# Quantised cross-attention, selective-scan (Mamba) layer and quantised feed-forward on a residual

A Trainium2 kernel in raw Bass, and a series of changes to it. Each change is traced through the code, then its result is given.

The kernel keeps the residual `xres` in SBUF and runs three phases over it: `xattn`, `mamba` and `ffn`, each a block with one instruction queue per engine. In `mamba` a group is 256 tokens and has 32 slots; while `group(g)` scans, multiplies and sums states, `prepare(g + 1, s)` builds the next group's normalised input, x and z tiles and step sizes. The tensor engine turns rows into `psT`, the scalar engine copies them to `xnT`, and the x and z projections rotate through the four banks of `psP`; `psO` receives the output projection, which the vector engine adds to `xres`. The first and last groups are unrolled and the middle ones run in a hardware loop, two per turn. Within the groups, order between engines comes from counted semaphores whose wait values are computed from the group, slot and tile numbers.

## The inputs

The reference program's inputs, by name, type and shape:

~~~text
x: float32 [32, 64, 512]
ctx_2048: float32 [32, 256, 512]
L0_xattn_wq: float32 [512, 512]
L0_xattn_bq: float32 [512]
L0_xattn_wkv: float32 [1024, 512]
L0_xattn_bkv: float32 [1024]
L0_xattn_wp: float32 [512, 512]
L0_xattn_bp: float32 [512]
L0_attn_norm_w: float32 [512]
L0_attn_in_proj_w: float32 [2048, 512]
L0_attn_conv_w: float32 [1024, 1, 4]
L0_attn_conv_b: float32 [1024]
L0_attn_x_proj_w: float32 [33, 1024]
L0_attn_dt_w: float32 [1024, 1]
L0_attn_dt_b: float32 [1024]
L0_attn_A_log: float32 [1024, 16]
L0_attn_D_param: float32 [1024]
L0_attn_out_proj_w: float32 [512, 1024]
L0_ffn_w1: float32 [2048, 512]
L0_ffn_g1: float32 [512]
L0_ffn_w2: float32 [2048, 512]
L0_ffn_g2: float32 [512]
L0_ffn_w3: float32 [512, 2048]
L0_ffn_g3: float32 [2048]
~~~

## The kernel

This version passes the check below. Parts that the changes do not touch are left out, as marked.

~~~python
from contextlib import ExitStack
import concourse.bass as bass
from concourse import mybir
F32 = mybir.dt.float32
BF16 = mybir.dt.bfloat16
F32R = mybir.dt.float32r
ALU = mybir.AluOpType
ACT = mybir.ActivationFunctionType
AX = mybir.AxisListType
P = 128
D = 512
B, L, LC = 32, 64, 256
NT = B * L
H, DH = 16, 32
DI = 1024
NS = 16
KC = 4
F = 2048
DC = D // P
U = NT // P
BU = P // L
CU = BU * LC
BLK = BU * DC
ROUND = 1.5 * 2.0 ** 23
class Chain:
    def __init__(self, eng, sem):
        self.eng, self.sem, self.base, self.n = eng, sem, 0, 0
    def link(self, ins):
        self.n += 1
        ins.then_inc(self.sem, 1)
        self.eng.wait_ge(self.sem, self.base + self.n)
    def enter(self, i, per):
        self.before, self.per = self.base + self.n, per
        self.base, self.n = self.before + i * per, 0
    def leave(self, turns):
        assert self.n == self.per, (self.n, self.per)
        self.base, self.n = self.before + turns * self.per, 0
def next_place(nc):
    return -(-nc.sbuf_base // 32) * 32
def constants(nc, ctx):
    c = {}
    c["ident"] = ctx.enter_context(nc.sbuf_tensor("ident", [P, P], F32))
    c["identb"] = ctx.enter_context(nc.sbuf_tensor("identb", [P, P], BF16))
    c["ones"] = ctx.enter_context(nc.sbuf_tensor("ones", [P, P], F32))
    c["mhalf"] = ctx.enter_context(nc.sbuf_tensor("mhalf", [P, 32], F32))
    c["rounder"] = ctx.enter_context(nc.sbuf_tensor("rounder", [P, 2], F32))
    zeroed = ctx.enter_context(nc.semaphore("zeroed"))
    made = ctx.enter_context(nc.semaphore("made"))
# ... lines 49 to 60 left out
        def _(dve):
            dve.wait_ge(made, 1)
            dve.tensor_copy(c["identb"][:], c["ident"][:])
    return c
def xattn(nc, io, c, xres, statsout, w):
    with ExitStack() as ctx:
        def sb(name, shape, dt=F32):
            return ctx.enter_context(nc.sbuf_tensor(name, shape, dt))
        def sem(name):
            return ctx.enter_context(nc.semaphore(name))
        def at(name, shape, offset):
            return nc.alloc_sbuf_tensor_at(name, shape, F32, offset=offset)[:]
        WKV_BYTES = DC * 2 * D * 4
# ... lines 74 to 113 left out
        psK = ctx.enter_context(nc.psum_tensor("psK", [P, 2, 512], F32))
        psS = ctx.enter_context(nc.psum_tensor("psS", [P, 2, 512], F32))
        psT = ctx.enter_context(nc.psum_tensor("psT", [P, 512], F32))
        psO = ctx.enter_context(nc.psum_tensor("psO", [P, 2, 512], F32))
        psM = ctx.enter_context(nc.psum_tensor("psM", [P, 512], F32))
# ... lines 119 to 138 left out
        SETUP_TURNS = 2 * DC + 1
        AHEAD = 2
        block = ctx.enter_context(nc.Block())
        @block.sync
        def _(sp):
            xs = io["x"].rearrange("(u p) d -> p u d", p=P)
            wkv = io["wkvT"].rearrange("(c p) k -> p c k", p=P)
            def load_first(p):
                sp.dma_start(ctx_raw[p], io["ctxT"][p]).then_inc(ctx_in[p], 16)
            load_first(0)
            sp.dma_start(wkv_raw[:, :, 0:D], wkv[:, :, 0:D]).then_inc(wk_in, 16)
            sp.dma_start(cols[:], io["qk_bias"]).then_inc(cols_in, 16)
            for n, name in enumerate(("wq", "wp")):
                sp.dma_start(wnat[n], io[name].rearrange("(c p) k -> p c k", p=P)).then_inc(wnat_in, 16)
            sp.dma_start(wkv_raw[:, :, D:2 * D], wkv[:, :, D:2 * D]).then_inc(wv_in, 16)
# ... lines 154 to 160 left out
            def load(u, p):
                sp.wait_ge(kv_done, (u - 1) * BLK)
                sp.dma_start(ctx_raw[p], io["ctxT"][bass.ds(u, 1)].rearrange("a p c t -> (a p) c t")).then_inc(ctx_in[p], 16)
# ... lines 164 to 169 left out
        def _(pool):
# ... lines 171 to 186 left out
            def spread_q(u, p, second):
                pool.wait_ge(ctx_split, min(u + 2, U) if type(u) is int else u + 2)
                pool.wait_ge(qT_made, u + 1)
                if second:
# ... lines 191 to 210 left out
        def _(dve):
# ... lines 212 to 214 left out
            def split_wkv(n):
                dve.wait_ge(wkv_hi_made, n + 1)
                part = slice(n * D, n * D + D)
                dve.tensor_tensor(wkv_lo[:, :, part].bitcast(F32R), wkv_raw[:, :, part], wkv_hi[:, :, part],
                                  ALU.subtract).then_inc(wkv_split, 1)
# ... lines 220 to 225 left out
            for n in range(2):
                for k in range(DC):
                    w = wnat[n][:, k, :]
                    link(dve.tensor_scalar(w, w, winv[:, n, k:k + 1], ROUND, ALU.mult, ALU.add))
                link(dve.tensor_scalar(wnat[n], wnat[n], ROUND + 127.0, ROUND - 127.0, ALU.min, ALU.max))
                dve.tensor_scalar(wint[n][:], wnat[n], ROUND, None, ALU.subtract).then_inc(wint_made, 1)
                if n == 0:
# ... lines 233 to 254 left out
            def quantise(row, scratch_max, s, inv, out):
# ... lines 256 to 258 left out
                link(dve.tensor_scalar(row[:], row[:], inv[:, 0:1], ROUND, ALU.mult, ALU.add))
                link(dve.tensor_scalar(row[:], row[:], ROUND + 127.0, ROUND - 127.0, ALU.min, ALU.max))
                return dve.tensor_scalar(out[:], row[:], ROUND, None, ALU.subtract)
            def prepare(u, first=False):
                link(dve.tensor_scalar(xn[:], xres[:, bass.ds(u, 1), :].rearrange("p a d -> p (a d)"),
                                       mv[:, bass.ds(u, 1), 0], rstd[:, bass.ds(u, 1)], ALU.subtract, ALU.mult))
                quantise(xn, xmax, sx, isx, xint).then_inc(xint_made, 1)
                if not first:
                    dve.wait_ge(sx_spread, u)
                dve.tensor_scalar(sdiag[:], c["ident"][:], sx[:, 0:1], None, ALU.mult).then_inc(sdiag_made, 1)
# ... lines 269 to 278 left out
            def maxima(u, i):
                dve.wait_ge(s_done, u * BLK + i + 1)
                if not (type(u) is int and u * BLK + i < 2):
                    dve.wait_ge(exp_made, u * BLK + i - 1)
                dve.tensor_reduce(nmax[:, i % 2, :], psS[:, i % 2, :].rearrange("p (h k) -> p h k", h=2), AX.X,
                                  ALU.max, negate=True).then_inc(max_made, 1)
# ... lines 285 to 297 left out
            def normalise(u):
                dve.wait_ge(on_made, 2 * u + 2)
                link(dve.tensor_tensor(on[:], on[:], bvB[:], ALU.add))
                quantise(on, omax, so, iso, oint).then_inc(oint_made, 1)
            def residual(u):
                dve.wait_ge(out_done, u + 1)
                dve.scalar_tensor_tensor(proj[:], psM[:], so[:, 0:1], swpB[:], ALU.mult, ALU.mult).then_inc(out_read, 1)
                dve.wait_ge(out_read, u + 1 + 1)
                link(dve.tensor_tensor(proj[:], proj[:], bpB[:], ALU.add))
                xu = xres[:, bass.ds(u, 1), :].rearrange("p a d -> p (a d)")
                link(dve.tensor_tensor(xu, xu, proj[:], ALU.add))
                dve.sem_inc(dve_turns, 1)
                dve.bn_stats(statsout[:, bass.ds(u, 1), :].rearrange("p a d -> p (a d)"), xu)
            def unit(u, before=True, after=True):
                for i in range(BLK):
                    if i < BLK - 1:
# ... lines 314 to 316 left out
                    if i == 0 and after:
                        prepare(u + 1)
                    if i == 0 and before:
                        evacuate(u - 1, 1)
                    if i == 1 and before:
                        normalise(u - 1)
                    if i == 4:
                        evacuate(u, 0)
                    if i == 5 and after:
                        queries(u + 1)
                    if i == 7 and before:
                        residual(u - 1)
            prepare(0, True)
            queries(0, True)
            statistics(range(4, U))
            maxima(0, 0)
            unit(0, before=False)
            dve.wait_ge(rstd_made, 2)
            with dve.Fori(0, U // 2 - 1) as i:
# ... lines 336 to 341 left out
            normalise(U - 1)
            residual(U - 1)
        @block.scalar
        def _(act):
            def wkv_high(n):
                act.wait_ge((wk_in, wv_in)[n], 16)
                part = slice(n * D, n * D + D)
                act.copy(wkv_hi[:, :, part].bitcast(F32R), wkv_raw[:, :, part]).then_inc(wkv_hi_made, 1)
            def weights_out(n, k):
                act.wait_ge(w_turned, n * DC + k + 1)
                act.copy(wT[n][:, :, k * P:(k + 1) * P], psMb).then_inc(wT_made, 1)
# ... lines 353 to 361 left out
            def xintT_out(u):
                act.wait_ge(xint_turned, u + 1)
                act.copy(xintT[:], psMb).then_inc(xintT_made, 1)
            def sx_out(u, first=False):
                act.wait_ge(sx_spread, u + 1)
                if not first:
                    act.wait_ge(qT_made, u)
                act.copy(sxB[:], psM[:, 0:P]).then_inc(sxB_made, 1)
            def ointT_out(u):
                act.wait_ge(oint_turned, u + 1)
                act.copy(ointT[:], psMb).then_inc(ointT_made, 1)
# ... lines 373 to 381 left out
            def probT_out(u, i):
                n = u * BLK + i
                act.wait_ge(p_turned, n + 1)
                if not (type(n) is int and n < 2):
                    act.wait_ge(o_done, n - 1)
                act.copy(probT[:, i % 2].rearrange("p k t -> p (k t)"), psT[:]).then_inc(probT_made, 1)
            def unit(u, p, before=True, after=True):
                for i in range(BLK):
                    if i < BLK - 1:
# ... lines 391 to 396 left out
                    if i == 1 and after:
                        xintT_out(u + 1)
                    if i == 2 and before:
                        ointT_out(u - 1)
                    if i == 3 and after:
# ... lines 402 to 417 left out
            exps(0, 0)
            unit(0, 0, before=False)
            with act.Fori(0, U // 2 - 1) as i:
                for p in range(2):
# ... lines 422 to 425 left out
        def _(pe):
# ... lines 427 to 434 left out
            def spread_swp():
                pe.wait_ge(wT_made, 2 * DC)
                pe.wait_ge(wsc_made, 3)
                pe.matmul(psM[:], c["ones"][:], xn[:], start=True, stop=True).then_inc(w_turned, 1)
                pe.wait_ge(wT_made, SETUP_TURNS)
# ... lines 440 to 448 left out
            def spread_sx(u, after_oint):
                pe.wait_ge(sdiag_made, u + 1)
                pe.wait_ge(xintT_made, u + 1)
                if after_oint:
                    pe.wait_ge(ointT_made, u - 1)
                pe.matmul(psM[:, 0:P], c["ones"][:], sdiag[:], start=True, stop=True).then_inc(sx_spread, 1)
# ... lines 455 to 461 left out
            def project_kv(u, k, p, first=False):
# ... lines 463 to 468 left out
                parts = ((wkv_hi, ctx_hi[p]), (wkv_lo, ctx_hi[p]), (wkv_hi, ctx_lo[p]))
                for n, (w, t) in enumerate(parts):
                    for m in range(DC):
                        if k < DC:
# ... lines 473 to 516 left out
            def turn_o(u):
                pe.wait_ge(oint_made, u + 1)
                for m in range(DC):
                    ins = pe.transpose(psMb[:, m, :], oint[:, m * P:(m + 1) * P], c["identb"][:])
                ins.then_inc(oint_turned, 1)
            def project_o(u):
                pe.wait_ge(ointT_made, u + 1)
                for m in range(DC):
                    ins = pe.matmul(psM[:], ointT[:, m, :], wT[1][:, m, :], start=(m == 0), stop=(m == DC - 1))
                ins.then_inc(out_done, 1)
            def unit(u, p, before=True, after=True):
                zero = type(u) is int and u == 0
                for i in range(BLK):
                    if i < BLK - 1:
                        scores(u, i + 1, p)
                    elif after:
                        scores(u + 1, 0, 1 - p)
                    if after and not (zero and i < AHEAD):
                        project_kv(u + 1, i, 1 - p)
                    turn_p(u, i)
                    if i:
                        values(u, i - 1, p, first=zero)
                    elif before:
                        values(u - 1, BLK - 1, 1 - p)
                    if i == 1 and after:
                        turn_x(u + 1)
                    if i == 2 and before:
                        if after:
                            pe.wait_ge(xintT_made, u + 2)
# ... lines 546 to 548 left out
                    if i == 3 and after:
                        spread_sx(u + 1, before)
                    if i == 4 and after:
                        project_q(u + 1)
                    if i == 6 and before:
                        if after:
                            pe.wait_ge(qT_made, u + 2)
                        project_o(u - 1)
            for k in range(DC):
                project_kv(0, k, 0, True)
            for k in range(DC):
                for n in range(2 * k, 2 * k + 2):
                    turn_weights(n // DC, n % DC)
                project_kv(0, DC + k, 0, True)
            spread_swp()
            turn_x(0, True)
            spread_sx(0, False)
            project_q(0)
            for k in range(AHEAD):
                project_kv(1, k, 1)
            scores(0, 0, 0)
            unit(0, 0, before=False)
            with pe.Fori(0, U // 2 - 1) as i:
                for p in range(2):
                    unit(2 * i + 1 + p, 1 - p)
            unit(U - 1, 1, after=False)
            values(U - 1, BLK - 1, 1)
            pe.wait_ge(out_read, U - 1 + 1)
            turn_o(U - 1)
            project_o(U - 1)
TG = 2 * P
BG = TG // L
NG = NT // TG
EC = DI // P
NQ = 4
SLOTS = EC * NS // NQ
XSLOT = [7, 8, 9, 10, 11, 12, 14, 15]
ZSLOT = [13, 16, 17, 19, 22, 24, 28, 31]
TSLOT = [2, 3]
SSLOT = 21
DSLOT = 26
LAG = 2
EARLY = 4
HALF = [slice(0, EARLY), slice(EARLY, EC)]
TILES = [t[1:] for t in sorted([(t, "x", k) for k, t in enumerate(XSLOT)] + [(t, "z", k) for k, t in enumerate(ZSLOT)])]
PLACE = {tile: n % 4 for n, tile in enumerate(TILES)}
BEFORE = {tile: (TILES[n - 4], n < 4) for n, tile in enumerate(TILES)}
def mamba_tensors(nc, ctx):
    def sb(name, shape, dt=F32):
        return ctx.enter_context(nc.sbuf_tensor(name, shape, dt))
    w = {
        "win_at": next_place(nc), "win": sb("winT", [P, DC, 2 * DI]), "wout": sb("woutT", [P, EC, D]), "xproj": sb("xprojT", [P, EC, 2 * NS + 1]),
        "alog": sb("alog", [P, EC, NS]), "vec": sb("vec", [P, DC + EC * (KC + 4)]),
    }
    w["in"] = ctx.enter_context(nc.semaphore("mamba_weights_in"))
    return w
def load_win(sp, io, w):
    sp.dma_start(w["win"][:], io["win"].rearrange("(c p) k -> p c k", p=P)).then_inc(w["in"], 16)
def load_mamba(sp, io, w):
    for name in ("wout", "xproj"):
        sp.dma_start(w[name][:], io[name].rearrange("(c p) k -> p c k", p=P)).then_inc(w["in"], 16)
    sp.dma_start(w["alog"][:], io["alog"].rearrange("(c p) k -> p c k", p=P)).then_inc(w["in"], 16)
    sp.dma_start(w["vec"][:], io["vec"]).then_inc(w["in"], 16)
def mamba(nc, io, c, xres, statsin, statsout, w):
    with ExitStack() as ctx:
        def sb(name, shape, dt=F32):
            return ctx.enter_context(nc.sbuf_tensor(name, shape, dt))
        def sem(name):
            return ctx.enter_context(nc.semaphore(name))
        vec = w["vec"]
        normw = vec[:, 0:DC]
# ... lines 620 to 638 left out
        ssm = nc.dram_tensor("ssm_rows", (2 * NS + 1, TG), F32, kind="Internal").ap()
        psY = ctx.enter_context(nc.psum_tensor("psY", [P, 2, 512], F32))
        psP = ctx.enter_context(nc.psum_tensor("psP", [P, 4, 512], F32))
        psT = ctx.enter_context(nc.psum_tensor("psT2", [P, 512], F32))
        psX = psT
        psO = ctx.enter_context(nc.psum_tensor("psO2", [P, 512], F32))
# ... lines 645 to 647 left out
        yr_made, y_turned, xnT_made = sem("yr_made"), sem("y_turned"), sem("xnT_made")
        xt_done, zt_done, xp_done, ns_done, out_done = (sem(n) for n in (
            "xt_done", "zt_done", "xp_done", "ns_done", "out2_done"))
        xpad_made, xth_made, zth_made, xss_made, soft_made, dA_made = (sem(n) for n in (
            "xpad_made", "xth_made", "zth_made", "xss_made", "soft_made", "dA_made"))
# ... lines 653 to 659 left out
        def _(sp):
            def wait(s, value):
                sp.wait_ge(s, value)
                sp.sem_inc(turns, 1)
            def rows(g, first=False):
# ... lines 665 to 673 left out
                for q in range(4):
                    if not first:
                        last = SLOTS * g - 4 + q + 1
                        wait(hc_made, last)
                        wait(dbu_made, last)
# ... lines 679 to 685 left out
        def _(pool):
# ... lines 687 to 692 left out
            def drive(g, s, p):
# ... lines 694 to 698 left out
                if not (type(g) is int and g == 0 and s < 4):
                    pool.wait_ge(ns_done, SLOTS * g + s - 3)
                pool.tensor_tensor(hs[:, s % 4], duT[:, s // 4, :].unsqueeze(1).to_broadcast([P, NQ, TG]),
                                   bc[:, 0, q * NQ:(q + 1) * NQ, :], ALU.mult).then_inc(dbu_made, 1)
            def inputs(g, half, p):
                r = HALF[half]
                pool.wait_ge(dt_made, 2 * g + half + 1)
                pool.wait_ge(u_made, EC * (g + 1))
                pool.tensor_tensor(duT[:, r, :], dtT[:, r, :], uT[p][:, r, :], ALU.mult).then_inc(du_made, 1)
            def group(g, p, after=True):
                for s in range(SLOTS):
                    if s == 31 and after:
                        inputs(g + 1, 0, 1 - p)
                    if s == 8:
                        inputs(g, 1, p)
                    drive(g, s, p)
# ... lines 715 to 721 left out
        def _(dve):
# ... lines 723 to 762 left out
            def finish_u(g, k, p, first=False):
                dve.wait_ge(xth_made, EC * g + k + 1)
                if k == 0 and not first:
                    dve.wait_ge(out_done, 2 * (g - 1))
                dve.scalar_tensor_tensor(uT[p][:, k, :], thx[:, k % 2, :], 1.0, cv[:, k % 4, :], ALU.add, ALU.mult).then_inc(u_made, 1)
            def finish_z(g, k):
                dve.wait_ge(zth_made, EC * g + k + 1)
                if not (type(g) is int and g == 0):
                    dve.wait_ge(gate_made, EC * (g - 1) + k + 1)
                dve.scalar_tensor_tensor(zs[:, k, :], thz[:, k % 2, :], 1.0, psP[:, PLACE["z", k], 0:TG], ALU.add, ALU.mult).then_inc(zs_made, 1)
            def dt_raw(g, half):
                dve.wait_ge(dtrow_in, 16 * g + 16)
                for k in range(EC)[HALF[half]]:
                    ins = dve.tensor_scalar(dtT[:, k, :], dtrow[:], dt_w[:, k:k + 1], dt_b[:, k:k + 1], ALU.mult, ALU.add)
                ins.then_inc(zraw_made, 1)
            def softplus(g, half):
                r = HALF[half]
                dve.wait_ge(soft_made, 2 * g + half + 1)
                dve.scalar_tensor_tensor(dtT[:, r, :], dtT[:, r, :], 0.0, duT[:, r, :], ALU.max, ALU.add).then_inc(dt_made, 1)
            def scan(g, s):
                n = SLOTS * g + s + 1
                dve.wait_ge(dA_made, n)
                dve.wait_ge(dbu_made, n)
# ... lines 786 to 788 left out
            def read_out(g, s):
                q = s % 4
                dve.wait_ge(scan_made, SLOTS * g + s + 1)
                dve.tensor_tensor(hs[:, s % 4], hs[:, s % 4], bc[:, 1, q * NQ:(q + 1) * NQ, :], ALU.mult).then_inc(hc_made, 1)
            def gate(g, k, p):
                dve.wait_ge(ns_done, SLOTS * g + 4 * (k + 1))
                u = uT[p][:, k, :]
                link(dve.scalar_tensor_tensor(u, u, skip[:, k:k + 1], psY[:, k % 2, 0:TG], ALU.mult, ALU.add))
                dve.scalar_tensor_tensor(u, u, 0.5, zs[:, k, :], ALU.mult, ALU.mult).then_inc(gate_made, 1)
            def residual(g, a):
                dve.wait_ge(out_done, 2 * g + a + 1)
                v = bass.ds(2 * g + a, 1)
                x = xres[:, v, :].rearrange("p a d -> p (a d)")
                dve.tensor_tensor(x, x, psO[:], ALU.add).then_inc(out_read, 1)
                dve.wait_ge(out_read, 2 * g + a + 1)
                dve.sem_inc(dve_turns, 1)
                dve.bn_stats(statsout[:, v, :].rearrange("p a d -> p (a d)"), x)
            def prepare(g, s, p):
                first = type(g) is int and g < 2
                if s == 0:
                    norm(g, type(g) is int and g == 0)
                if s - LAG - 1 in XSLOT:
                    convolve(g, XSLOT.index(s - LAG - 1))
                if s - LAG - 3 in XSLOT:
                    finish_u(g, XSLOT.index(s - LAG - 3), p, first)
                if s - LAG - 1 in ZSLOT:
                    finish_z(g, ZSLOT.index(s - LAG - 1))
                if s in (DSLOT, SLOTS):
                    dt_raw(g, s // SLOTS)
                if s in (DSLOT + 3, SLOTS + 4):
                    softplus(g, s // SLOTS)
            def group(g, p, before=True, after=True):
                for s in range(SLOTS):
                    if s < SLOTS - 1:
                        scan(g, s + 1)
                    elif after:
                        scan(g + 1, 0)
                    read_out(g, s)
                    if s == 1 and before:
                        gate(g - 1, EC - 1, 1 - p)
                    if s > 1 and s % 4 == 1:
                        gate(g, s // 4 - 1, p)
                    prepare(g, s + SLOTS, p)
                    if before and s in (6, 9):
                        residual(g - 1, (s - 6) // 3)
                    if after:
                        prepare(g + 1, s, 1 - p)
            for s in range(SLOTS):
                prepare(0, s, 0)
            scan(0, 0)
            group(0, 0, before=False)
            with dve.Fori(0, NG // 2 - 1) as i:
                ch.enter(i, 2 * 24)
                for p in (1, 0):
                    group(2 * i + 2 - p, p)
            ch.leave(NG // 2 - 1)
            group(NG - 1, 1, after=False)
            gate(NG - 1, EC - 1, 1)
            residual(NG - 1, 0)
            residual(NG - 1, 1)
        @block.scalar
        def _(act):
            ch = Chain(act, achain)
            act.wait_ge(w["in"], 80)
            act.activation(decay[:], w["alog"][:], ACT.Exp).then_inc(aexp_made, 1)
            act.wait_ge(zeros_made, 2)
            act.wait_ge(ready, 1)
            def decays(g, s, p):
                if s in (0, 4 * EARLY):
                    act.wait_ge(dt_made, 2 * g + 1 + s // (4 * EARLY))
                if not (type(g) is int and g == 0 and s < 2):
                    act.wait_ge(scan_made, SLOTS * g + s - 1)
                k = s // 4
                d = dtT[:, k, :].rearrange("p (b t) -> p b t", b=BG)[:, :, 1:L]
                for n in range(NQ):
                    m = s % 4 * NQ + n
                    ins = act.activation(dA[:, s % 2, n, :, 1:L], d, ACT.Exp, scale=decay[:, k, m:m + 1])
                ins.then_inc(dA_made, 1)
            def soften(g, half, part):
                r = HALF[half]
                if part == 0:
                    act.wait_ge(zraw_made, 2 * g + half + 1)
                    if not (type(g) is int and g == 0):
                        act.wait_ge(dbu_made, SLOTS * g - (1 - half) * 4 * (EC - EARLY))
                    ch.link(act.activation(duT[:, r, :], dtT[:, r, :], ACT.Abs))
                if part == 1:
                    ch.link(act.activation(duT[:, r, :], duT[:, r, :], ACT.Exp, scale=-1.0))
                if part == 2:
                    act.activation(duT[:, r, :], duT[:, r, :], ACT.Ln, bias=1.0).then_inc(soft_made, 1)
            def prepare(g, s, p):
                zero = type(g) is int and g == 0
                t = s - LAG
                if t in TSLOT:
                    a = TSLOT.index(t)
                    act.wait_ge(y_turned, 2 * g + a + 1)
                    act.copy(xnT[:, :, a * P:(a + 1) * P], psT[:].rearrange("p (c t) -> p c t", c=DC)).then_inc(xnT_made, 1)
                if t in XSLOT:
                    k = XSLOT.index(t)
                    act.wait_ge(xt_done, EC * g + k + 1)
                    if k > 1 or not zero:
                        act.wait_ge(conv_made, EC * g + k - 1)
                    if k > 3 or not zero:
                        act.wait_ge(u_made, EC * g + k - 3)
                    src = psP[:, PLACE["x", k], 0:TG]
                    act.copy(xpad[:, k % 2, :, KC - 1:], src.rearrange("p (b t) -> p b t", b=BG))
                    act.activation(cv[:, k % 4, :], src, ACT.Identity, bias=conv_b[:, k:k + 1],
                                   scale=tap[:, k, KC - 1:KC]).then_inc(xpad_made, 1)
                if t - 2 in XSLOT:
                    k = XSLOT.index(t - 2)
                    act.wait_ge(conv_made, EC * g + k + 1)
                    if k > 1 or not zero:
                        act.wait_ge(u_made, EC * g + k - 1)
                    act.activation(thx[:, k % 2, :], cv[:, k % 4, :], ACT.Tanh).then_inc(xth_made, 1)
                if t in ZSLOT:
                    k = ZSLOT.index(t)
                    act.wait_ge(zt_done, EC * g + k + 1)
                    if k > 1 or not zero:
                        act.wait_ge(zs_made, EC * g + k - 1)
                    act.activation(thz[:, k % 2, :], psP[:, PLACE["z", k], 0:TG], ACT.Tanh, scale=0.5).then_inc(zth_made, 1)
                if t == SSLOT:
                    act.wait_ge(xp_done, g + 1)
                    if not zero:
                        act.wait_ge(ssm_out, 16 * g)
                    act.copy(xss[:], psX[0:2 * NS + 1, 0:TG]).then_inc(xss_made, 1)
                for half, start in enumerate((DSLOT, SLOTS + 1)):
                    if 0 <= s - start < 3:
                        soften(g, half, s - start)
            def group(g, p, after=True):
                for s in range(SLOTS):
                    if s < SLOTS - 1:
                        decays(g, s + 1, p)
                    elif after:
                        decays(g + 1, 0, 1 - p)
                    prepare(g, s + SLOTS, p)
                    if after:
                        prepare(g + 1, s, 1 - p)
            for s in range(SLOTS):
                prepare(0, s, 0)
            decays(0, 0, 0)
            group(0, 0)
            with act.Fori(0, NG // 2 - 1) as i:
                ch.enter(i, 2 * 4)
                for p in (1, 0):
                    group(2 * i + 2 - p, p)
            ch.leave(NG // 2 - 1)
            group(NG - 1, 1, after=False)
        @block.tensor
        def _(pe):
            def add_states(g, s):
                pe.wait_ge(hc_made, SLOTS * g + s + 1)
                k = s // 4
                if s % 4 == 0 and not (type(g) is int and g == 0 and k < 2):
                    pe.wait_ge(gate_made, EC * g + k - 1)
                for n in range(NQ):
                    ins = pe.matmul(psY[:, k % 2, 0:TG], c["ident"][:], hs[:, s % 4, n, :],
                                    start=(s % 4 == 0 and n == 0), stop=(s % 4 == 3 and n == NQ - 1))
                ins.then_inc(ns_done, 1)
            def project_out(g, a, part, p):
                if part == 0:
                    pe.wait_ge(gate_made, EC * (g + 1))
                    if not (type(g) is int and g == 0 and a == 0):
                        pe.wait_ge(out_read, 2 * g + a)
                for k in range(3 * part, min(3 * part + 3, EC)):
                    ins = pe.matmul(psO[:], uT[p][:, k, a * P:(a + 1) * P], w["wout"][:, k, :],
                                    start=(k == 0), stop=(k == EC - 1))
                if part == 2:
                    ins.then_inc(out_done, 1)
            def prepare(g, s, p):
                zero = type(g) is int and g == 0
                if s in TSLOT:
                    a = TSLOT.index(s)
                    pe.wait_ge(yr_made, 2 * g + a + 1)
                    if a:
                        pe.wait_ge(xnT_made, 2 * g + a)
                    elif not zero:
                        pe.wait_ge(xss_made, g)
                    for m in range(DC):
                        ins = pe.transpose(psT[:, m * P:(m + 1) * P], yr[:, a, m * P:(m + 1) * P], c["ident"][:])
                    ins.then_inc(y_turned, 1)
                for kind, slots, done in (("x", XSLOT, xt_done), ("z", ZSLOT, zt_done)):
                    if s in slots:
                        k = slots.index(s)
                        if s == XSLOT[0]:
                            pe.wait_ge(xnT_made, 2 * g + 2)
                        (was, m), back = BEFORE[kind, k]
                        if not (zero and back):
                            pe.wait_ge(xpad_made if was == "x" else zs_made, EC * (g - back) + m + 1)
                        for m in range(DC):
                            r = (k if kind == "x" else EC + k) * P
                            ins = pe.matmul(psP[:, PLACE[kind, k], 0:TG], w["win"][:, m, r:r + P], xnT[:, m, :],
                                            start=(m == 0), stop=(m == DC - 1))
                        ins.then_inc(done, 1)
                if s == SSLOT:
                    pe.wait_ge(u_made, EC * (g + 1))
                    if not zero:
                        pe.wait_ge(xss_made, g)
                    for k in range(EC):
                        ins = pe.matmul(psX[0:2 * NS + 1, 0:TG], w["xproj"][:, k, :], uT[p][:, k, :],
                                        start=(k == 0), stop=(k == EC - 1))
                    ins.then_inc(xp_done, 1)
            def group(g, p, before=True, after=True):
                for s in range(SLOTS):
                    if before and 2 <= s < 8:
                        project_out(g - 1, (s - 2) // 3, (s - 2) % 3, 1 - p)
                    if after:
                        prepare(g + 1, s, 1 - p)
                    add_states(g, s)
            pe.wait_ge(ready, 1)
            for s in range(SLOTS):
                prepare(0, s, 0)
            group(0, 0, before=False)
            with pe.Fori(0, NG // 2 - 1) as i:
                for p in (1, 0):
                    group(2 * i + 2 - p, p)
            group(NG - 1, 1, after=False)
            for a in range(2):
                for part in range(3):
                    project_out(NG - 1, a, part, 1)
HC = F // 512
HK = F // P
EPS_W = 1e-8
HBANK = [2, 0, 1, 2]
ABANK = [0, 1]
def ffn_weights(nc, io, c, wb, coef):
    with ExitStack() as ctx:
        def sb(name, shape, dt=F32):
            return ctx.enter_context(nc.sbuf_tensor(name, shape, dt))
        def sem(name):
            return ctx.enter_context(nc.semaphore(name))
        raw = [sb(f"w{j}_raw", [P, 4 * F]) for j in range(3)]
        sums, mean, inv, lns = sb("w_sums", [P, 3]), sb("w_mean", [P, 3]), sb("w_inv", [P, 3]), sb("w_lns", [P, 2, 3])
        psW = ctx.enter_context(nc.psum_tensor("psW", [P, 3], F32))
        w_in = [sem(f"w{j}_in") for j in range(3)]
# ... lines 1022 to 1025 left out
        with nc.Block() as block:
            @block.sync
            def _(sp):
                for j, n in enumerate((DC, DC, HK)):
                    sp.dma_start(raw[j][:].rearrange("p (c k) -> p c k", c=n),
                                 io[f"w{j + 1}"].rearrange("(c p) k -> p c k", p=P)).then_inc(w_in[j], 16)
# ... lines 1032 to 1054 left out
            def _(pe):
                for j in range(3):
                    pe.wait_ge(summed, j + 1)
                    if j:
                        pe.wait_ge(mean_made, 2 * j - 1)
                    pe.matmul(psW[:, j:j + 1], c["ones"][:], sums[:, j:j + 1], start=True, stop=True).then_inc(spread, 1)
# ... lines 1061 to 1067 left out
def ffn(nc, io, c, xres, statsin, wb, coef):
    with ExitStack() as ctx:
        def sb(name, shape, dt=F32):
            return ctx.enter_context(nc.sbuf_tensor(name, shape, dt))
        def sem(name):
            return ctx.enter_context(nc.semaphore(name))
# ... lines 1074 to 1092 left out
        psT = ctx.enter_context(nc.psum_tensor("psT3", [P, 3, 512], F32))
        psG = ctx.enter_context(nc.psum_tensor("psG", [P, 2, 512], F32))
        psU = ctx.enter_context(nc.psum_tensor("psU", [P, 2, 512], F32))
        psD = ctx.enter_context(nc.psum_tensor("psD", [P, 512], F32))
# ... lines 1097 to 1122 left out
            def gained(u, first=False):
                pool.wait_ge(yr_made, u + 1)
                if not first:
                    pool.wait_ge(aint_made, 2 * u)
                pool.tensor_tensor(ga[:, 1, :], yr[:], gB[1][:], ALU.mult).then_inc(ga2_made, 1)
# ... lines 1128 to 1146 left out
        def _(dve):
# ... lines 1148 to 1160 left out
            def prepare(u, first=False):
                if not first:
                    dve.wait_ge(ga2_made, u)
                v = bass.ds(u, 1)
                dve.tensor_scalar(yr[:], xres[:, v, :].rearrange("p a d -> p (a d)"), mv[:, v, 0], rr[:, v],
                                  ALU.subtract, ALU.mult).then_inc(yr_made, 1)
                dve.wait_ge(yr_made, u + 1)
                if not first:
                    dve.wait_ge(aint_made, 2 * u - 1)
                link(dve.tensor_tensor(ga[:, 0, :], yr[:], gB[0][:], ALU.mult))
                dve.tensor_reduce(amax[:, 0:1], ga[:, 0, :], AX.X, ALU.max, apply_absolute_value=True)
            def scale_inputs(u, first=False):
                dve.wait_ge(ga2_made, u + 1)
                link(dve.tensor_reduce(amax[:, 1:2], ga[:, 1, :], AX.X, ALU.max, apply_absolute_value=True))
                link(dve.tensor_scalar(sa[:], amax[:], 1e-4, 1.0 / 127.0, ALU.max, ALU.mult))
                dve.reciprocal(isa[:], sa[:]).then_inc(isa_made, 1)
            def clip_inputs(u):
                for j in range(2):
                    dve.wait_ge(aint_made, 2 * u + j + 1)
                    dve.tensor_scalar(qa[:, j, :], qa[:, j, :], ROUND + 127.0, ROUND - 128.0, ALU.min, ALU.max).then_inc(aclip_made, 1)
            def factors(u, first=False):
                if not first:
# ... lines 1183 to 1196 left out
            def hidden_max(u, s):
                dve.wait_ge(hg_made, HC * u + s + 1)
                dve.tensor_reduce(hmax[:, s:s + 1], hg[:, 512 * s:512 * s + 512], AX.X, ALU.max,
                                  apply_absolute_value=True).then_inc(hmax_made, 1)
            def mean_square(u):
                dve.wait_ge(sq_made, HC * (u + 1))
                link(dve.tensor_reduce(sq[:], ssq[:], AX.X, ALU.add))
                dve.tensor_scalar(sq[:], sq[:], 1.0 / F, 1e-8, ALU.mult, ALU.add).then_inc(sq_summed, 1)
# ... lines 1205 to 1212 left out
            def clip_hidden(u):
                dve.wait_ge(hint_made, u + 1)
                dve.tensor_scalar(qh[:], qh[:], ROUND + 127.0, ROUND - 128.0, ALU.min, ALU.max).then_inc(hclip_made, 1)
            def output_scale(u):
                if not (type(u) is int and u == 0):
                    dve.wait_ge(row_made, u)
                link(dve.tensor_scalar(k3[:, 0:1], sh[:], coef[:, 2:3], None, ALU.mult))
# ... lines 1220 to 1272 left out
        def _(act):
# ... lines 1274 to 1279 left out
            def inputs_turned(u):
                for j in range(2):
                    act.wait_ge(a_turned, 2 * u + j + 1)
                    act.activation(aT[:, j].rearrange("p c t -> p (c t)"), psT[:, ABANK[j], :], ACT.Identity, bias=rounder[:, 1:2]).then_inc(aT_made, 1)
# ... lines 1284 to 1297 left out
            def hidden_out(u, first=False):
                act.wait_ge(ish_made, u + 1)
                if not first:
                    act.wait_ge(h_turned, HC * u)
                act.activation(qh[:], hg[:], ACT.Identity, bias=rounder[:, 0:1], scale=ish[:, 0:1]).then_inc(hint_made, 1)
            def hidden_turned(u, s):
                act.wait_ge(h_turned, HC * u + s + 1)
                if not (type(u) is int and u == 0):
                    act.wait_ge(d_done, HC * (u - 1) + s + 1)
                act.activation(hT[:, 4 * s:4 * s + 4, :].rearrange("p c t -> p (c t)"), psT[:, HBANK[s], :], ACT.Identity,
                               bias=rounder[:, 1:2]).then_inc(hT_made, 1)
            def unit(u, before=True, after=True, first=False):
                gates(u, 1, first)
                if before:
                    hidden_out(u - 1, type(u) is int and u == 1)
                if after:
# ... lines 1314 to 1318 left out
                if after:
                    inputs_turned(u + 1)
                if before:
                    hidden_turned(u - 1, 0)
                    hidden_turned(u - 1, 1)
                squares(u, 2)
                squares(u, 3)
                if after:
                    gates(u + 1, 0)
                if before:
                    hidden_turned(u - 1, 2)
                    hidden_turned(u - 1, 3)
# ... lines 1331 to 1333 left out
            gates(0, 0, True)
            unit(0, before=False, first=True)
            unit(1)
            with act.Fori(2, U - 1) as u:
# ... lines 1338 to 1343 left out
        def _(pe):
# ... lines 1345 to 1354 left out
            def expand(u, s, first=False):
                if s == 0:
                    pe.wait_ge(aT_made, 2 * u + 2)
                for j, (ps, done) in enumerate(((psG, g_done), (psU, u_done))):
                    if j == 0 and not (first and s < 2):
                        pe.wait_ge(h_made, HC * u + s - 1)
# ... lines 1361 to 1416 left out
def program(nc, io, phases=3):
    with ExitStack() as ctx:
        xres = ctx.enter_context(nc.sbuf_tensor("xres", [P, U, D], F32))
        stats1 = ctx.enter_context(nc.sbuf_tensor("stats_mamba", [P, U, 6], F32))
        stats2 = ctx.enter_context(nc.sbuf_tensor("stats_ffn", [P, U, 6], F32))
# ... lines 1422 to 1426 left out
        wb = [ctx.enter_context(nc.sbuf_tensor(f"w{j}b", [P, n, F * DC // n], BF16)) for j, n in enumerate((DC, DC, HK))]
        coef = ctx.enter_context(nc.sbuf_tensor("coef", [P, 3], F32))
        ffn_weights(nc, io, c, wb, coef)
        ffn(nc, io, c, xres, stats2, wb, coef)
def kernel(**inputs):
# ... lines 1432 to 1444 left out
    def chunked(v, n):
        return v.reshape(n, P, -1).transpose(1, 0, 2).reshape(P, -1)
# ... lines 1447 to 1457 left out
    for name, v in laid.items():
        arrays["in_" + name] = np.ascontiguousarray(v)
        io[name] = nc.dram_tensor("in_" + name, v.shape, mybir.dt.from_np(v.dtype), kind="ExternalInput").ap()
    io["out"] = nc.dram_tensor("out_x", (NT, D), F32, kind="ExternalOutput").ap()
# ... lines 1462 to 1465 left out
~~~

## The check

Each version is built for the chip and then run in the instruction-level simulator with its race detector on. The run must end, and the outputs must be finite and agree with the reference within bounds. A version can fail by a data race (a PSUM bank conflict among them), a semaphore race, a deadlock, NaN or inf, wrong values, a read of memory that it has not written, or a refusal by the build. The simulator fills memory that was never written with NaN and refuses most reads of bytes that still belong to an earlier tile.

## Change 1, to the kernel above

~~~diff
--- before.py
+++ after.py
@@ -880,6 +880,8 @@
                 t = s - LAG
                 if t in TSLOT:
                     a = TSLOT.index(t)
+                    if a == 0 and not zero:
+                        act.wait_ge(zt_done, EC * g)
                     act.wait_ge(y_turned, 2 * g + a + 1)
                     act.copy(xnT[:, :, a * P:(a + 1) * P], psT[:].rearrange("p (c t) -> p c t", c=DC)).then_inc(xnT_made, 1)
                 if t in XSLOT:
@@ -910,7 +912,7 @@
                     if not zero:
                         act.wait_ge(ssm_out, 16 * g)
                     act.copy(xss[:], psX[0:2 * NS + 1, 0:TG]).then_inc(xss_made, 1)
-                for half, start in enumerate((DSLOT, SLOTS + 1)):
+                for half, start in enumerate((DSLOT + 1, SLOTS + 1)):
                     if 0 <= s - start < 3:
                         soften(g, half, s - start)
             def group(g, p, after=True):
~~~

The change makes the scalar engine wait on `zt_done` before its first `xnT` copy of a later group, and starts the first-half `soften` one slot later. Two things are to be checked: whether the tensor engine reaches `zt_done` of `EC * g` without needing anything behind that wait, and whether `soft_made` arrives for `softplus` at `DSLOT + 3` without a wait cycle.

`TSLOT[0]` is 2, so `prepare(g + 1, 4)` inside `group(g)` waits for `zt_done` 8g + 8. Three slots earlier the same queue ran `prepare(g, 33)`, where `t` is `ZSLOT[7]`, 31, and `act.wait_ge(zt_done, EC * g + k + 1)` with k = 7 asked for the same 8g + 8. The tensor engine issues that tile at slot 31 of the previous group's turn. The new wait is therefore already met when it is reached, and `not zero` skips group 0.

`dt_raw` raises `zraw_made` at vector slot 26. The `soften` parts now fall on scalar slots 27, 28 and 29, and `softplus` waits for `soft_made` at vector slot 29. Up to part 2 the scalar engine needs `scan_made` only through `scan(g, 28)`, issued at vector slot 27. Part 0's `dbu_made` count, 32g + 16, was already needed by `scan(g, 15)` at vector slot 14. Vector slot 29 thus waits for scalar work that needs nothing behind it. Each half keeps its two `ch.link` steps, so a loop turn still has 8.

Verdict: it passes the check.

Result: the version passed the check.

## Change 2, to the kernel above

~~~diff
--- before.py
+++ after.py
@@ -582,11 +582,13 @@
 EC = DI // P
 NQ = 4
 SLOTS = EC * NS // NQ
-XSLOT = [7, 8, 9, 10, 11, 12, 14, 15]
-ZSLOT = [13, 16, 17, 19, 22, 24, 28, 31]
-TSLOT = [2, 3]
-SSLOT = 21
+XSLOT = [6, 10, 11, 12, 13, 14, 15, 16]
+ZSLOT = [5, 17, 18, 19, 20, 24, 27, 30]
+TSLOT = [1, 2]
+SSLOT = 22
 DSLOT = 26
+OSLOT = [2, 3, 4, 7, 8, 9]
+RSLOT = [6, 11]
 LAG = 2
 EARLY = 4
 HALF = [slice(0, EARLY), slice(EARLY, EC)]
@@ -880,6 +882,8 @@
                 t = s - LAG
                 if t in TSLOT:
                     a = TSLOT.index(t)
+                    if a == 0 and not zero:
+                        act.wait_ge(zt_done, EC * g)
                     act.wait_ge(y_turned, 2 * g + a + 1)
                     act.copy(xnT[:, :, a * P:(a + 1) * P], psT[:].rearrange("p (c t) -> p c t", c=DC)).then_inc(xnT_made, 1)
                 if t in XSLOT:
@@ -968,7 +972,7 @@
                 for kind, slots, done in (("x", XSLOT, xt_done), ("z", ZSLOT, zt_done)):
                     if s in slots:
                         k = slots.index(s)
-                        if s == XSLOT[0]:
+                        if s == min(XSLOT + ZSLOT):
                             pe.wait_ge(xnT_made, 2 * g + 2)
                         (was, m), back = BEFORE[kind, k]
                         if not (zero and back):
~~~

The change sets new slot tables, adds a `zt_done` wait before the `xnT` copy, and puts the tensor engine's `xnT_made` wait at the earliest x or z slot. Two things are to be checked: whether the first matmul of each group on `xnT` follows both copies, and whether each `finish_z` comes after the `gate` whose `gate_made` it awaits in the vector engine's order.

The first z tile stands at slot 5 and the first x tile at slot 6, so `min(XSLOT + ZSLOT)` is 5 and the z tile's matmuls come behind `pe.wait_ge(xnT_made, 2 * g + 2)`. Each group adds two increments, one per copy at scalar steps 3 and 4, so that value means both copies. The copies need `y_turned` from tensor slots 1 and 2. The added `zt_done` count was already awaited at the previous group's step 32, for the `Tanh` of z tile 7. The first reader follows both copies without a cycle.

`finish_z(g + 1, k)` runs at step `ZSLOT[k] + 3`: 8, 20, 21, 22, 23, 27, 30, 33. It awaits `gate(g, k)`, which stands at slot 4k + 5: 5, 9, 13, 17, 21, 25, 29, and for k = 7 slot 1 of the next turn. Step 33 is that same slot 1, where the gate line precedes `prepare(g, s + SLOTS, p)`. Every gate is issued before its waiter. In `psP`, x tile 3 at slot 12 needs z tile 0 finished, which is vector slot 8. `OSLOT` and `RSLOT` have no reader yet.

Verdict: it passes the check.

Result: the version passed the check.

## Change 3, on top of change 2

~~~diff
--- before.py
+++ after.py
@@ -831,8 +831,8 @@
                     if s > 1 and s % 4 == 1:
                         gate(g, s // 4 - 1, p)
                     prepare(g, s + SLOTS, p)
-                    if before and s in (6, 9):
-                        residual(g - 1, (s - 6) // 3)
+                    if before and s in RSLOT:
+                        residual(g - 1, RSLOT.index(s))
                     if after:
                         prepare(g + 1, s, 1 - p)
             for s in range(SLOTS):
@@ -882,8 +882,6 @@
                 t = s - LAG
                 if t in TSLOT:
                     a = TSLOT.index(t)
-                    if a == 0 and not zero:
-                        act.wait_ge(zt_done, EC * g)
                     act.wait_ge(y_turned, 2 * g + a + 1)
                     act.copy(xnT[:, :, a * P:(a + 1) * P], psT[:].rearrange("p (c t) -> p c t", c=DC)).then_inc(xnT_made, 1)
                 if t in XSLOT:
@@ -992,8 +990,8 @@
                     ins.then_inc(xp_done, 1)
             def group(g, p, before=True, after=True):
                 for s in range(SLOTS):
-                    if before and 2 <= s < 8:
-                        project_out(g - 1, (s - 2) // 3, (s - 2) % 3, 1 - p)
+                    if before and s in OSLOT:
+                        project_out(g - 1, OSLOT.index(s) // 3, OSLOT.index(s) % 3, 1 - p)
                     if after:
                         prepare(g + 1, s, 1 - p)
                     add_states(g, s)
~~~

The change places `project_out` and `residual` by `OSLOT` and `RSLOT` and removes the scalar engine's `zt_done` wait before the `xnT` copy. Two things are to be checked: whether `y_turned` alone keeps that copy behind the previous group's last matmul on `xnT`, and whether `out_done` and `out_read` order every use of `psO` at the new slots without a wait cycle.

`ZSLOT[7]` is 30, so the last matmul on `xnT` of one group precedes, in the tensor engine's queue, the transposes of the next group at slots 1 and 2. The Trainium skill, page "TensorE: Matmul & The Clock Gate", states that matmuls start and complete in program order, and that a transpose is a matmul with transpose mode on. When `y_turned` reaches 2g + 1, the previous group's reads of `xnT` are over. Within a group, the first reader at slot 5 still waits for `xnT_made` 2g + 2, so the removed wait guarded nothing further.

`project_out(g - 1, 0, ...)` takes slots 2, 3, 4 and raises `out_done` to 2g - 1. `residual(g - 1, 0)` at vector slot 6 waits for that; its latest other need of the tensor engine, through `drive(g, 7)`, is `ns_done` 32g + 4, from slot 3. Slot 7 waits for `out_read` 2g - 1 before restarting `psO`. Slot 9 raises `out_done` to 2g, which vector slot 11 awaits in `residual(g - 1, 1)` and again in `finish_u(g + 1, 0)`. Every use alternates, and each wait names earlier work.

Verdict: it passes the check.

Result: the version passed the check.

## Change 4, on top of change 1

~~~diff
--- before.py
+++ after.py
@@ -912,7 +912,7 @@
                     if not zero:
                         act.wait_ge(ssm_out, 16 * g)
                     act.copy(xss[:], psX[0:2 * NS + 1, 0:TG]).then_inc(xss_made, 1)
-                for half, start in enumerate((DSLOT + 1, SLOTS + 1)):
+                for half, start in enumerate((DSLOT, SLOTS + 1)):
                     if 0 <= s - start < 3:
                         soften(g, half, s - start)
             def group(g, p, after=True):
~~~

The change starts the first-half `soften` at `DSLOT` again, one slot earlier, and keeps the `zt_done` wait before the `xnT` copy. Two things are to be checked: whether `zraw_made` from `dt_raw` can arrive in that slot without needing a later scalar-engine step, and whether the `dbu_made` wait covers every `drive` that still reads the half of `duT` being overwritten.

Vector slot 26 of `group(g)` runs `scan(g, 27)`, `read_out(g, 26)` and then `dt_raw(g + 1, 0)`. The scan needs `dA_made` 32g + 28 from `decays(g, 27)`, the first step of scalar slot 26, while `soften` part 0 is the last step of that slot. The `xss` copy lies at scalar slot 23. The next need, `decays(g, 28)`, comes at vector slot 27, after `zraw_made` is raised. The increment therefore arrives, and parts 0 to 2 at slots 26, 27 and 28 precede `softplus` at 29.

`drive(g, s)` reads `duT[:, s // 4, :]`, so slices 0 to 3, which are `HALF[0]`, are read by drives 0 to 15. For group g + 1 the wait asks for `dbu_made` 32(g + 1) - 16 = 32g + 16, and each drive adds one, so it covers exactly drives 0 to 15. `scan(g, 15)` needed the same count at vector slot 14, so the wait closes no circle. The next writer, `inputs(g + 1, 0, 1 - p)`, waits for `dt_made`, which `softplus` raises after reading `duT`.

Verdict: it passes the check.

Result: the version passed the check.

## Change 5, on top of change 3

~~~diff
--- before.py
+++ after.py
@@ -882,6 +882,8 @@
                 t = s - LAG
                 if t in TSLOT:
                     a = TSLOT.index(t)
+                    if a == 0 and not zero:
+                        act.wait_ge(zt_done, EC * g)
                     act.wait_ge(y_turned, 2 * g + a + 1)
                     act.copy(xnT[:, :, a * P:(a + 1) * P], psT[:].rearrange("p (c t) -> p c t", c=DC)).then_inc(xnT_made, 1)
                 if t in XSLOT:
@@ -970,7 +972,7 @@
                 for kind, slots, done in (("x", XSLOT, xt_done), ("z", ZSLOT, zt_done)):
                     if s in slots:
                         k = slots.index(s)
-                        if s == min(XSLOT + ZSLOT):
+                        if s == XSLOT[0]:
                             pe.wait_ge(xnT_made, 2 * g + 2)
                         (was, m), back = BEFORE[kind, k]
                         if not (zero and back):
~~~

The change adds a `zt_done` wait before the scalar engine's first `xnT` copy of a later group and ties the tensor engine's `xnT_made` wait to `XSLOT[0]`. Two things are to be checked: whether `zt_done` reaches `EC * g` without depending on that copy, and whether every x and z matmul on `xnT` is issued after the `xnT_made` wait of its group.

`TSLOT[0]` is 1, so the new wait stands at `prepare(g + 1, 3)` and asks for `zt_done` 8g + 8. The scalar engine already asked for that count at `prepare(g, 32)`, before the `Tanh` of z tile 7, and the tensor engine issues that tile at slot 30 of the turn before. The count does not depend on the copy. It counts z tiles only through the previous group, and `not zero` skips it in group 0.

`XSLOT[0]` is 6 and `ZSLOT[0]` is 5, so `pe.wait_ge(xnT_made, 2 * g + 2)` comes one slot after the first z tile. At slot 5 that tile's matmuls read all 256 columns of `xnT[:, m, :]`, with only `xnT_made` 2g + 1 awaited, at slot 2. That orders the first copy, columns 0 to 127.

The copy with `a` = 1 writes columns 128 to 255 once `y_turned` is 2g + 2, which the slot 2 transposes raise ahead of the slot 5 matmuls. Write and reads are unordered, in group 0 first. `xnT` is raced, and a chip could read the second half before it is written.

Verdict: it fails with a data race.

Result: the version failed with a data race.

~~~text
RaceCondition: Single-core race (core 0)
WRITE(xnT) without proper synchronization with prior op READ(xnT) which is PE instruction #3322, but this WRITE is only synchronized with PE instructions through #3321.
Prior Instruction I-6172 :  PE Matmult out=[dt.float32@psP_set:[[2048, 128], [1, 256]]] in=[dt.float32@xnT_set:[[1024, 128], [1, 256]], dt.float32@winT_set+1024:[[8192, 128], [1, 128]]] start_tensor_calc=True stop_tensor_calc=False tile_size=(128, 128) tile_position=(0, 0) 
Current Instruction I-4846 : ACT TensorCopy wait:S[y_turned]>=2 out=[dt.float32@xnT_set+128:[[1024, 128], [256, 4], [1, 128]]] in=[dt.float32@psT2_set:[[512, 128], [1, 512]]]  update:S[xnT_made]++1
~~~
